# A change to a kernel

A Trainium2 kernel in Tile for eight cores. Each change is traced through the code before it is run; then its result is given, and at the end why.

## The inputs

From the reference program:

~~~python
kernel_name = 'mk_prb_d1_jaxref_r8_406f87'
~~~

The reference program's inputs, by name, type and shape, before any split over the cores:

~~~text
L0_attn_x: bfloat16 [16, 512, 128]
L0_attn_Wq: bfloat16 [128, 128]
L0_attn_bq: bfloat16 [128]
L0_attn_Wk: bfloat16 [128, 128]
L0_attn_bk: bfloat16 [128]
L0_attn_Wv: bfloat16 [128, 128]
L0_attn_bv: bfloat16 [128]
L0_attn_Wo: bfloat16 [128, 128]
L0_attn_bo: bfloat16 [128]
L0_ffn_Wm: bfloat16 [128, 128]
L0_ffn_bm: bfloat16 [128]
L0_ffn_expert_emb: bfloat16 [16, 16]
L0_ffn_W1: bfloat16 [16, 16, 64]
L0_ffn_b1: bfloat16 [16, 64]
L0_ffn_W2: bfloat16 [16, 64, 16]
L0_ffn_b2: bfloat16 [16, 16]
L0_ffn_Wo: bfloat16 [128, 128]
L0_ffn_bo: bfloat16 [128]
~~~

## The kernel

This version passes the check below.

~~~python
import contextlib
import numpy as np
import ml_dtypes
import concourse.bass as bass
import concourse.tile as tile
from concourse import mybir
from concourse.libnrt import (
    PhysicalAddress,
    get_dma_mask_from_physical,
    logical_to_physical_core_id,
)
dt = mybir.dt
AF = mybir.ActivationFunctionType
OP = mybir.AluOpType
AX = mybir.AxisListType
ENG = mybir.EngineType
BF, F32 = dt.bfloat16, dt.float32
NB = 2
T = 512
NT = 4
NEG = -1.0e9
BOUND = 75.0
SCALE = 8.0 ** -0.5
EPS = 1e-5
def input_shard_spec():
    return {"L0_attn_x": (("core_a", "core_b", "hbm"), None, None)}
def _consts():
    p = np.arange(128)
    f = np.zeros((128, 128 + 128 + 4 + 8), np.float32)
    f[:, 0:128] = np.eye(128)
    f[:, 128:256] = (p[:, None] // 8) == (p[None, :] // 8)
    for j in range(4):
        f[:, 256 + j] = ((p // 8) % 4) == j
    for v in range(2):
        own = ((p // 16) % 2) == v
        for eh in range(2):
            hit = ((p % 16) // 8) == eh
            f[:, 260 + v * 4 + eh * 2] = own & hit
            f[:, 260 + v * 4 + eh * 2 + 1] = np.where(own & ~hit, NEG, 0.0)
    g = np.zeros((128, 552), np.float32)
    g[:, 0:128] = np.eye(128)
    g[:, 128:256] = (p[:, None] // 16) == (p[None, :] // 16)
    g[:, 256:272] = (p[:, None] % 16) == np.arange(16)[None, :]
    g[:, 288:296] = (p[:, None] // 16) == np.arange(8)[None, :]
    for gq in range(2):
        for hl in range(4):
            for o in range(16):
                g[16 * (4 * gq + hl) + o, 296 + 128 * gq + 32 * hl + o] = 1
    return f, g.astype(ml_dtypes.bfloat16)
def kernel(tc, ins, outs):
    nc = tc.nc
    V, S, G, PE, SP = nc.vector, nc.scalar, nc.gpsimd, nc.tensor, nc.sync
    I = ins
    out = outs[0]
    cf_np, cb_np = _consts()
    cf_d = nc.inline_tensor(cf_np, name="const_f")
    cb_d = nc.inline_tensor(cb_np, name="const_b")
    ml_d = [nc.dram_tensor(f"ml_scratch{b}", [2, 2, 8, 4, T], BF) for b in range(NB)]
    mg_d = [nc.dram_tensor(f"mg_scratch{b}", [2, 2, 8, 4, T], BF) for b in range(NB)]
    t_d = [nc.dram_tensor(f"t_scratch{b}", [2, 16, 4, T], BF) for b in range(NB)]
    with contextlib.ExitStack() as st:
        const = st.enter_context(tc.sbuf_pool(name="const", bufs=1))
        work = st.enter_context(tc.sbuf_pool(name="work", bufs=1))
        psum = contextlib.ExitStack()
        ps = psum.enter_context(tc.tile_pool(name="ps", bufs=1, space=bass.MemoryType.PSUM))
        def ct(shape, d, name):
            return const.tile(shape, d, name=name)
        def wt(shape, d, name, tag=None, bufs=1):
            return work.tile(shape, d, name=name, tag=tag, bufs=bufs) if tag else work.tile(shape, d, name=name)
        def big(name):
            return ps.tile([128, 1024], F32, name=name, tag="s", bufs=3)
        def bank1(shape, d, name):
            if late:
                return late[0].tile(shape, d, name=name, tag="o", bufs=2)
            return ps.tile(shape, d, name=name, tag="m", bufs=1)
        late = []
        class Bank:
            def __init__(self):
                self.first = None
            def mm(self, o, a, b, **kw):
                i = PE.matmul(o, a, b, start=self.first is None, stop=True, skip_group_check=True, **kw)
                if self.first is None:
                    self.first = i
                return i
        pass
        pass
        x = [ct([128, NT, 128], BF, f"x{b}") for b in range(NB)]
        cf = ct([128, 268], F32, "cf")
        cb = ct([128, 552], BF, "cb")
        wq, wk, wv, wm, woa, wof = (ct([128, 128], BF, n) for n in ("wq", "wk", "wv", "wm", "woa", "wof"))
        bqc, bmc, bmp, bvc = (ct([128, 1], BF, n) for n in ("bqc", "bmc", "bmp", "bvc"))
        emb = ct([128, 16], BF, "emb")
        w1c = ct([128, 2, 64], BF, "w1c")
        w2c = ct([128, 8, 16], BF, "w2c")
        b1r = ct([128, 64], BF, "b1r")
        b2r = ct([128, 16], BF, "b2r")
        borow = ct([2, 128], BF, "borow")
        SP.dma_start(out=x[0][:], in_=I["L0_attn_x"][0].rearrange("(p n) c -> p n c", n=NT))
        S.dma_start(out=cf[:], in_=cf_d[:, :])
        SP.dma_start(out=x[1][:], in_=I["L0_attn_x"][1].rearrange("(p n) c -> p n c", n=NT))
        SP.dma_start(out=wk[:], in_=I["L0_attn_Wk"][:, :])
        SP.dma_start(out=wq[:], in_=I["L0_attn_Wq"][:, :])
        SP.dma_start(out=wm[:], in_=I["L0_ffn_Wm"][:, :])
        SP.dma_start(out=cb[:], in_=cb_d[:, :])
        for gq in range(2):
            SP.dma_start(
                out=bmp[64 * gq : 64 * gq + 64, :],
                in_=I["L0_ffn_bm"][64 * gq : 64 * gq + 64].rearrange("(h d) -> d h", h=4).unsqueeze(2),
            )
        SP.dma_start(out=bmc[:], in_=I["L0_ffn_bm"][:].unsqueeze(1))
        SP.dma_start(out=wv[:], in_=I["L0_attn_Wv"][:, :])
        SP.dma_start(out=emb[:], in_=I["L0_ffn_expert_emb"][:, :].unsqueeze(0).to_broadcast([8, 16, 16]))
        bq32, bm32 = ct([128, 1], F32, "bq32"), ct([128, 1], F32, "bm32")
        eps = ct([128, 1], F32, "eps")
        ones32 = ct([128, 1], F32, "ones32")
        ones2 = ct([2, 128], BF, "ones2")
        G.dma_start(out=bqc[:], in_=I["L0_attn_bq"][:].unsqueeze(1))
        G.memset(eps[:], EPS)
        G.memset(ones32[:], 1.0)
        va = ct([128, NB, 3, 4, 16, 9], BF, "va")
        ks = [ct([128, 4, 9, 64], BF, f"ks{b}") for b in range(NB)]
        def fixed(b):
            G.memset(ks[b][:, :, 1:9:3, :], 0.0)
            G.memset(va[:, b, 0, :, :, 8:9], 1.0)
            G.memset(va[64:128, b, 1, 1:4], 0.0)
            G.memset(va[0:64, b, 1, 1:4, :, 8:9], 1.0)
            G.memset(va[0:64, b, 2, 1:4], 0.0)
            G.memset(va[64:128, b, 2, 1:4, :, 8:9], 1.0)
        fixed(0)
        fixed(1)
        def small_loads():
            G.memset(ones2[:], 1.0)
            G.dma_start(out=bvc[:], in_=I["L0_attn_bv"][:].unsqueeze(1))
            G.dma_start(out=borow[0:1, :], in_=I["L0_attn_bo"][:].unsqueeze(0))
            G.dma_start(out=borow[1:2, :], in_=I["L0_ffn_bo"][:].unsqueeze(0))
            G.memset(b2p[:], 0.0)
        SP.dma_start(out=b1r[:], in_=I["L0_ffn_b1"][:, :].unsqueeze(0).to_broadcast([8, 16, 64]))
        SP.dma_start(out=b2r[:], in_=I["L0_ffn_b2"][:, :].unsqueeze(0).to_broadcast([8, 16, 16]))
        SP.dma_start(out=w1c[:], in_=I["L0_ffn_W1"].rearrange("(eh e) d i -> (e d) eh i", eh=2))
        for eh in range(2):
            SP.dma_start(
                out=w2c[64 * eh : 64 * eh + 64, :, :],
                in_=I["L0_ffn_W2"][8 * eh : 8 * eh + 8].rearrange("e i o -> i e o"),
            )
        SP.dma_start(out=woa[:], in_=I["L0_attn_Wo"][:, :])
        SP.dma_start(out=wof[:], in_=I["L0_ffn_Wo"][:, :])
        idf, hones, kmask = cf[:, 0:128], cf[:, 128:256], cf[:, 256:260]
        idb, bdm, rsel, hsel = cb[:, 0:128], cb[:, 128:256], cb[:, 256:288], cb[:, 288:296]
        xnT = [wt([128, T], BF, f"xnT{b}") for b in range(NB)]
        xnT32 = [wt([128, T], F32, f"xnT32{b}") for b in range(NB)]
        qx = [wt([128, 768], BF, f"qx{b}") for b in range(NB)]
        kc = [wt([128, T], BF, f"kc{b}") for b in range(NB)]
        km = [wt([128, 4, T], BF, f"km{b}") for b in range(NB)]
        okp = [wt([128, 1], F32, f"okp{b}") for b in range(NB)]
        xn = [wt([128, NT, 128], F32, f"xn{b}", "xn", 2) for b in range(NB)]
        mv = [wt([128, NT, 2], F32, f"mv{b}") for b in range(NB)]
        rstd = [wt([128, NT], F32, f"rstd{b}") for b in range(NB)]
        xp_, kp_, qp_, vp_ = {}, {}, {}, {}
        xt = wt([128, T], BF, "xt0", "cs", 2)
        S.preload_act_table_set("natural_log_exp_and_others")
        stt_ = [wt([128, NT, 6], F32, f"stt{b}") for b in range(NB)]
        def aggr(b):
            for n in range(NT):
                V.bn_aggr(out=mv[b][:, n, :], in_=stt_[b][:, n, :])
            S.activation(out=rstd[b][:], in_=mv[b][:, :, 1], func=AF.Ln, bias=eps[:])
            S.activation(out=rstd[b][:], in_=rstd[b][:], func=AF.Exp, scale=-0.5)
        def stats(b):
            for n in range(NT):
                V.bn_stats(out=stt_[b][:, n, :], in_=x[b][:, n, :])
            aggr(b)
        last_dve = [None]
        def norm(b):
            for n in range(NT):
                last_dve[0] = V.tensor_scalar(
                    out=xn[b][:, n, :], in0=x[b][:, n, :], scalar1=mv[b][:, n, 0:1], scalar2=rstd[b][:, n : n + 1],
                    op0=OP.subtract, op1=OP.mult,
                )
        def xpose(b):
            xp_[b] = bank1([128, T], F32, f"xp{b}")
            for n in range(NT):
                PE.transpose(xp_[b][:, 128 * n : 128 * n + 128], xn[b][:, n, :], idf)
        def xnt(b):
            V.tensor_copy(
                out=xnT[b][:].rearrange("c (p n) -> c n p", n=NT),
                in_=xp_[b][:].rearrange("c (n p) -> c n p", n=NT),
            )
        def xnt32(b, eng):
            (eng.copy if eng is S else eng.tensor_copy)(out=xnT32[b][:], in_=xp_[b][:])
        def first_qk():
            xp = [big("xp0_0"), big("xp0_1"), ps.tile([128, 128], F32, name="xp0_2", tag="o", bufs=1)]
            xp.append(bank1([128, 128], F32, "xp0_3"))
            qk = big("qk0")
            for n in range(NT):
                PE.transpose(xp[n][:, 0:128], xn[0][:, n, :], idf)
                S.copy(out=xt[:, 128 * n : 128 * n + 128], in_=xp[n][:, 0:128])
            for n in range(NT):
                c = slice(128 * n, 128 * n + 128)
                PE.matmul(qk[:, c], wk[:], xt[:, c], start=True, stop=True)
                PE.matmul(qk[:, T + 128 * n : T + 128 * n + 128], wq[:], xt[:, c], start=True, stop=True)
            kp_[0] = qk[:, 0:T].rearrange("c (n p) -> c p n", n=NT)
            qp_[0] = qk[:, T : 2 * T].rearrange("c (n m p) -> c m p n", n=NT, m=4)
            xp_[0] = xp
        def kproj(b):
            kp = bank1([128, T], F32, f"kp{b}")
            PE.matmul(kp[:], wk[:], xnT[b][:], start=True, stop=True)
            kp_[b] = kp[:].rearrange("c (p n) -> c p n", n=NT)
        def qproj(b):
            qp = bank1([128, T], F32, f"qp{b}")
            PE.matmul(qp[:], wq[:], xnT[b][:], start=True, stop=True)
            qp_[b] = qp[:].rearrange("c (m p n) -> c m p n", m=4, n=NT)
        ab = [wt([128, 2], F32, f"ab{b}") for b in range(NB)]
        def kevac(b):
            V.tensor_copy(out=kc[b][:].rearrange("c (p n) -> c p n", n=NT), in_=kp_[b])
        def kred(b):
            V.tensor_reduce(out=ab[b][:, 1:2], in_=kc[b][:], axis=AX.X, op=OP.max, apply_absolute_value=True)
        def qevac(b, eng):
            o = qx[b][:].rearrange("c (m t) -> c m t", m=4)[:, :, 0:128]
            o4 = o.rearrange("c m (p n) -> c m p n", n=NT)
            if eng is S:
                S.activation(out=o4, in_=qp_[b], func=AF.Identity, bias=bq32[:])
            else:
                V.tensor_scalar(out=o4, in0=qp_[b], scalar1=bq32[:], scalar2=None, op0=OP.add)
        def qred(b):
            o = qx[b][:].rearrange("c (m t) -> c m t", m=4)[:, :, 0:128]
            V.tensor_reduce(out=ab[b][:, 0:1], in_=o, axis=AX.XY, op=OP.max, apply_absolute_value=True)
        def kprod(b):
            abp = wt([128, 1], F32, f"abp{b}")
            V.tensor_tensor(out=abp[:], in0=ab[b][:, 0:1], in1=ab[b][:, 1:2], op=OP.mult)
            V.tensor_copy(
                out=qx[b][:].rearrange("p (m c) -> p m c", m=4)[:, 0:3, 128:192],
                in_=qx[b][:, 0:64].unsqueeze(1).to_broadcast([128, 3, 64]),
            )
            return abp
        def kbound(b, abp):
            bnd = bank1([128, 1], F32, f"bnd{b}")
            PE.matmul(bnd[:], hones, abp[:], start=True, stop=True)
            return bnd
        def kguard_a(b):
            return kbound(b, kprod(b))
        def kguard_b(b, bnd):
            V.tensor_scalar(out=okp[b][:], in0=bnd[:], scalar1=BOUND / SCALE, scalar2=None, op0=OP.is_le)
            kmo = wt([128, 4], F32, f"kmo{b}")
            V.tensor_scalar(out=kmo[:], in0=kmask, scalar1=okp[b][:], scalar2=None, op0=OP.mult)
            return kmo
        def kmasked(b, kmo, j, e1=None, e2=None):
            e1, e2 = e1 or V, e2 or V
            e1.tensor_scalar(
                out=km[b][:, j, :], in0=kc[b][:], scalar1=kmo[:, j : j + 1], scalar2=None, op0=OP.mult
            )
            o = ks[b][:, j].rearrange("p (c t) k -> p c t k", c=3)[:, :, 0:3:2, :]
            kv = kc[b][:, 64:448].rearrange("p (c t k) -> p c t k", c=3, t=2)
            e2.tensor_scalar(out=o, in0=kv, scalar1=kmo[:, j : j + 1], scalar2=None, op0=OP.mult)
        def vproj(b, part, eng):
            vevac(b, part, eng, vmm(b, part))
        def vmm(b, part):
            n = 4 if part == 0 else 3
            vp = bank1([128, n * 128], F32, f"vp{b}_{part}")
            for i in range(n):
                o = 128 * i + 64 * part
                PE.matmul(vp[:, 128 * i : 128 * i + 128], xnT[b][:, o : o + 128], wv[:], start=True, stop=True)
            return vp
        def vevac(b, part, eng, vp):
            n = 4 if part == 0 else 3
            vv = vp[:].rearrange("p (i h d) -> p i h d", i=n, h=16)
            cp = eng.copy if eng is S else eng.tensor_copy
            if part == 0:
                cp(out=va[:, b, 0, :, :, 0:8], in_=vv)
            else:
                cp(out=va[0:64, b, 1, 1:4, :, 0:8], in_=vv[0:64])
                cp(out=va[64:128, b, 2, 1:4, :, 0:8], in_=vv[64:128])
        OT = [wt([128, T], BF, f"OT{b}") for b in range(NB)]
        on = [wt([128, NT, 16, 8], BF, f"on{b}") for b in range(NB)]
        def scores(b, j, half):
            tl = [big(f"s{b}_{j}_{half}_{i}") for i in range(2)]
            def mm(c0, lhsT, q0, n, start=True, stop=True):
                for g in range(4):
                    r = slice(32 * g, 32 * g + 32)
                    c = 512 * (g % 2) + c0
                    PE.matmul(
                        tl[g // 2][:, c : c + n], lhsT[r], qx[b][r, q0 : q0 + n], start=start, stop=stop,
                        tile_position=(32 * g, 0),
                    )
            kj = km[b][:, j]
            kv = ks[b][:, j].rearrange("p t k -> p (t k)")
            def edges(c0, c):
                mm(c0, kv[:, 192 * c : 192 * c + 128], 192 * (c + 1), 64, True, False)
                mm(c0, kv[:, 192 * c + 64 : 192 * c + 192], 192 * c + 64, 64, False, True)
            if half == 0:
                mm(64, kj[:, 128:256], 128, 192)
                edges(0, 0)
                mm(320, kj[:, 256:384], 0, 64)
                edges(256, 1)
            else:
                mm(64, kj[:, 384:512], 512, 192)
                edges(0, 2)
                mm(256, kj[:, 256:384], 384, 128)
                mm(384, kj[:, 0:128], 0, 128)
            return tl
        WID = (384, 512)
        def exps(b, j, half, tl):
            res = []
            for i in range(2):
                p = wt([128, 2, 512], BF, f"p{b}_{j}_{half}_{i}", "p", 4)
                S.activation(
                    out=p[:, :, 0 : WID[half]], in_=tl[i][:].rearrange("p (h t) -> p h t", h=2)[:, :, 0 : WID[half]], func=AF.Exp,
                    scale=SCALE,
                )
                res.append(p)
            return res
        def pv(b, j, half, ps_, o, bank):
            pairs_ = ((1, 128),) if half == 0 else ((3, 128), (2, 256), (0, 384))
            edges_ = ((0, 0), (1, 256)) if half == 0 else ((2, 0),)
            for g in range(4):
                p = ps_[g // 2][:, g % 2]
                h = 4 * g + j
                for m, c in pairs_:
                    c0 = m * 36 + g * 9
                    bank.mm(o[:, c0 : c0 + 9], p[:, c : c + 128], va[:, b, 0, m, h, :])
                for e, c in edges_:
                    c0 = 144 + g * 81 + e * 27
                    bank.mm(o[:, c0 : c0 + 27], p[:, c : c + 128], va[:, b, :, e + 1, h, :])
        def finish_group(b, j, o):
            ov = o[:, 0:144].rearrange("p (n h d) -> p n h d", n=NT, h=4)
            ev = o[:, 144:468].rearrange("p (h c d) -> p h c d", h=4, c=3)
            osb = wt([128, NT, 4, 9], F32, f"osb{b}_{j}", "osb", 2)
            V.tensor_copy(out=osb[:], in_=ov)
            ds = wt([64, 4, 9], F32, f"ds{b}_{j}", "ds", 2)
            V.tensor_reduce(
                out=ds[:], in_=ev[64:128, :, :, 0:9].rearrange("p h c d -> p h d c"), axis=AX.X, op=OP.add,
            )
            V.tensor_tensor(
                out=osb[0:64, 1:4], in0=osb[0:64, 1:4], in1=ev[0:64, :, :, 9:18].rearrange("p h c d -> p c h d"),
                op=OP.add,
            )
            V.tensor_tensor(
                out=osb[64:128, 0:3], in0=osb[64:128, 0:3],
                in1=ev[0:64, :, :, 18:27].rearrange("p h c d -> p c h d"), op=OP.add,
            )
            V.tensor_tensor(out=osb[0:64, 0], in0=osb[0:64, 0], in1=ds[:], op=OP.add)
            rs = wt([128, NT, 4], F32, f"rs{b}_{j}", "rs", 2)
            V.reciprocal(out=rs[:], in_=osb[:, :, :, 8])
            V.tensor_tensor(
                out=on[b][:].rearrange("p n (g j) d -> p n g j d", j=4)[:, :, :, j],
                in0=osb[:, :, :, 0:8], in1=rs[:].unsqueeze(3).to_broadcast([128, NT, 4, 8]), op=OP.mult,
            )
        def finish_batch(b, pool):
            otp = pool.tile([128, T], BF, name=f"otp{b}", tag="o", bufs=1 if pool is ps else 2)
            for n in range(NT):
                PE.transpose(otp[:, 128 * n : 128 * n + 128], on[b][:, n].rearrange("p h d -> p (h d)"), idb)
            V.tensor_copy(out=OT[b][:], in_=otp[:])
        bd = ct([128, 8, 16], BF, "bd")
        bd2 = bd[:].rearrange("p h e -> p (h e)")
        wmT = ct([128, 128], BF, "wmT")
        wmp = ct([128, 128], BF, "wmp")
        we = ct([128, 128], F32, "we")
        trep = wt([128, NB, 8, T], BF, "trep")
        mlr, mgr = {}, {}
        wop = ct([128, 2, 128], BF, "wop")
        mb = ct([128, 2, 2, 64], BF, "mb")
        b2p = ct([128, 2, 4, 32], BF, "b2p")
        cbs = ct([128, 128], F32, "cbs")
        xr = [wt([128, NT, 128], F32, f"xr{b}", "xn", 2) for b in range(NB)]
        ohT = [wt([128, 2, T], BF, f"ohT{b}") for b in range(NB)]
        gT = [wt([128, T], BF, f"gT{b}") for b in range(NB)]
        lp_, oh_, ml_, mg_, g_ = {}, {}, {}, {}, {}
        def wmt():
            G.tensor_tensor(
                out=bd[:], in0=bdm.rearrange("p (h e) -> p h e", h=8),
                in1=emb[:].unsqueeze(1).to_broadcast([128, 8, 16]), op=OP.mult,
            )
            wtp = big("wtp")[:].bitcast(BF)[:, 0:128]
            PE.transpose(wtp, wm[:], idb)
            V.tensor_copy(out=wmT[:], in_=wtp)
        def wmperm():
            V.tensor_copy(
                out=wmp[:].rearrange("c (g d h) -> c g d h", g=2, d=16),
                in_=wm[:].rearrange("c (g h d) -> c g d h", g=2, h=4),
            )
            V.tensor_copy(out=bm32[:], in_=bmp[:])
        def wemb():
            wep = bank1([128, 128], F32, "wep")
            PE.matmul(wep[:], wmT[:], bd2, start=True, stop=True)
            S.copy(out=we[:], in_=wep[:])
        def tproj(b, xin, eng, tp):
            PE.matmul(tp[:], wmp[:], xin, start=True, stop=True)
            tT = wt([128, T], BF, f"tT{b}", "tT", 1) if 0 else wt([128, T], BF, f"tT{b}")
            if eng is S:
                S.activation(out=tT[:], in_=tp[:], func=AF.Identity, bias=bm32[:])
            else:
                V.tensor_scalar(out=tT[:], in0=tp[:], scalar1=bm32[:], scalar2=None, op0=OP.add)
            SP.dma_start(out=t_d[b].ap().rearrange("g d h t -> (g d h) t"), in_=tT[:])
            for gq in range(2):
                SP.dma_start(
                    out=trep[:, b, 4 * gq : 4 * gq + 4].rearrange("p h t -> p (h t)"),
                    in_=t_d[b][gq].rearrange("d h t -> d (h t)").unsqueeze(0).to_broadcast([8, 16, 4 * T]),
                )
        NH = NT * 8
        def logits_mm(b, lp, ns=range(NT)):
            for n in ns:
                PE.matmul(lp[:, n], bmc[:].to_broadcast([128, 128]), bd2, start=True, stop=False)
                PE.matmul(lp[:, n], xnT32[b][:, 128 * n : 128 * n + 128], we[:], start=False, stop=True)
        def logits_evac(b, lp):
            L = wt([128, NH, 16], F32, f"L{b}", "L", 1)
            V.tensor_copy(out=L[:].rearrange("p a e -> p (a e)"), in_=lp.rearrange("p n c -> p (n c)"))
            lp_[b] = L[:]
        def bc(t):
            return t[:].unsqueeze(2).to_broadcast([128, NH, 16])
        mlr_, mgr_ = (
            [wt([128, 4, T], BF, f"{name}{i}") for i in range(n)] for name, n in (("mlr", 5), ("mgr", 8))
        )
        def top(b):
            L = lp_[b]
            m1, m2 = (wt([128, NH], F32, f"{n}{b}") for n in ("m1", "m2"))
            oh1, oh2 = (wt([128, NH, 16], BF, f"{n}{b}") for n in ("oh1", "oh2"))
            L2 = wt([128, NH, 16], F32, f"L2{b}", "L2", 1)
            D = wt([128, NH, 16], F32, f"D{b}", "D", 1)
            g2 = wt([128, NH], F32, f"g2{b}")
            ml = wt([128, NT, 2, 64], BF, f"ml{b}", "ml", 1)
            oh_[b], ml_[b] = (oh1, oh2), ml
            def low(k, eng):
                ohv = oh_[b][k][:].rearrange("p (n g h) e -> p n g e h", n=NT, g=2)
                mlv = ml[:].rearrange("p n k (g e h) -> p n k g e h", g=2, e=8)
                for gq in range(2):
                    eng.tensor_tensor(
                        out=mlv[:, :, k, gq], in0=ohv[:, :, gq, 0:8], in1=ohv[:, :, gq, 8:16], op=OP.add
                    )
            def second():
                V.scalar_tensor_tensor(
                    out=L2[:].rearrange("p a e -> p (a e)"), in0=oh1[:].rearrange("p a e -> p (a e)"), scalar=-1e30,
                    in1=L.rearrange("p a e -> p (a e)"), op0=OP.mult, op1=OP.add,
                )
                (V if b else G).tensor_tensor(out=D[:], in0=L2[:], in1=bc(m1), op=OP.subtract)
            def exps_():
                S.activation(out=D[:], in_=D[:], func=AF.Exp)
                S.activation(out=g2[:], in_=g2[:], func=AF.Exp)
            return {
                "m1": lambda: V.tensor_reduce(out=m1[:], in_=L, axis=AX.X, op=OP.max),
                "oh1": lambda: V.tensor_tensor(out=oh1[:], in0=L, in1=bc(m1), op=OP.is_equal),
                "second": second,
                "low0": lambda: low(0, V if b else G),
                "m2": lambda: V.tensor_reduce(out=m2[:], in_=L2[:], axis=AX.X, op=OP.max),
                "oh2": lambda: V.tensor_tensor(out=oh2[:], in0=L2[:], in1=bc(m2), op=OP.is_equal),
                "gap": lambda: V.tensor_tensor(out=g2[:], in0=m2[:], in1=m1[:], op=OP.subtract),
                "low1": lambda: low(1, V),
                "exps": exps_,
                "gates": lambda: gates(b, D, g2),
            }
        def replicate(b, dst, d, src, bufs):
            SP.dma_start(out=d[b].ap().rearrange("k g e h t -> (k g e h) t"), in_=src)
            for k in range(2):
                for gq in range(2):
                    t = dst[b, gq, k] = bufs[(4 * b + 2 * k + gq) % len(bufs)]
                    SP.dma_start(
                        out=t[:].rearrange("p h t -> p (h t)"),
                        in_=d[b][k, gq].rearrange("e h t -> e (h t)").unsqueeze(1).to_broadcast([8, 16, 4 * T]),
                    )
        def flip(tp, src, i):
            for n in range(NT):
                PE.transpose(tp[:, i, 128 * n : 128 * n + 128], src(n), idb)
        fl_ = {}
        def ml_pe(b):
            tp = fl_["ml", b] = bank1([128, 1, T], BF, f"mlp{b}")
            flip(tp, lambda n: ml_[b][:, n].rearrange("p k c -> p (k c)"), 0)
        def ml_flip(b):
            mlT = wt([128, T], BF, f"mlT{b}")
            tp = fl_["ml", b]
            V.tensor_copy(out=mlT[:], in_=tp[:, 0])
            replicate(b, mlr, ml_d, mlT[:], mlr_)
        def gates(b, D, g2):
            ssum, g1 = (wt([128, NH], F32, f"{n}{b}") for n in ("ssum", "g1"))
            V.tensor_reduce(out=ssum[:], in_=D[:], axis=AX.X, op=OP.add)
            V.tensor_scalar(out=ssum[:], in0=ssum[:], scalar1=1.0, scalar2=None, op0=OP.add)
            V.reciprocal(out=g1[:], in_=ssum[:])
            V.tensor_tensor(out=g2[:], in0=g2[:], in1=g1[:], op=OP.mult)
            mg = wt([128, NT, 2, 64], BF, f"mg{b}", "mg", 1)
            gsum = wt([128, NH, 16], BF, f"gsum{b}", "L" if b else "gsum", 1)
            gt2 = wt([128, NH, 16], BF, f"gt2{b}", "gt2", 1)
            for k, g in enumerate((g1, g2)):
                gv = g[:].rearrange("p (n g h) -> p n g h", n=NT, g=2)
                for gq in range(2):
                    sl = slice(32 * gq, 32 * gq + 32)
                    G.tensor_tensor(
                        out=mg[:, :, k, sl].rearrange("p n (e h) -> p n e h", e=8),
                        in0=ml_[b][:, :, k, sl].rearrange("p n (e h) -> p n e h", e=8),
                        in1=gv[:, :, gq].unsqueeze(2).to_broadcast([128, NT, 8, 4]), op=OP.mult,
                    )
            G.tensor_tensor(out=gsum[:], in0=oh_[b][0][:], in1=bc(g1), op=OP.mult)
            G.tensor_tensor(out=gt2[:], in0=oh_[b][1][:], in1=bc(g2), op=OP.mult)
            G.tensor_tensor(out=gsum[:], in0=gsum[:], in1=gt2[:], op=OP.add)
            mg_[b], g_[b] = mg, gsum
        def mg_pe(b):
            tp = fl_["mg", b] = bank1([128, 1, T], BF, f"mgp{b}")
            flip(tp, lambda n: mg_[b][:, n].rearrange("p k c -> p (k c)"), 0)
        def mg_flip(b):
            mgT = wt([128, T], BF, f"mgT{b}")
            tp = fl_["mg", b]
            V.tensor_copy(out=mgT[:], in_=tp[:, 0])
            replicate(b, mgr, mg_d, mgT[:], mgr_)
        def oh_pe(b):
            tp = fl_["oh", b] = bank1([128, 2, T], BF, f"ohp{b}")
            for k in range(2):
                flip(tp, lambda n: oh_[b][k][:, 8 * n : 8 * n + 8].rearrange("p h e -> p (h e)"), k)
        def oh_flip(b):
            V.tensor_copy(out=ohT[b][:], in_=fl_["oh", b][:])
        def g_flip(b):
            tp = bank1([128, 1, T], BF, f"gp{b}")
            flip(tp, lambda n: g_[b][:, 8 * n : 8 * n + 8].rearrange("p h e -> p (h e)"), 0)
            V.tensor_copy(out=gT[b][:], in_=tp[:, 0])
        def expert_weights():
            for v in range(2):
                for eh in range(2):
                    c0 = 260 + v * 4 + eh * 2
                    V.tensor_scalar(
                        out=mb[:, v, eh, :], in0=b1r[:], scalar1=cf[:, c0 : c0 + 1], scalar2=cf[:, c0 + 1 : c0 + 2],
                        op0=OP.mult, op1=OP.add,
                    )
        def expert_out():
            for gq in range(2):
                G.tensor_tensor(
                    out=b2p[:, gq, :, 0:16], in0=b2r[:].unsqueeze(1).to_broadcast([128, 4, 16]),
                    in1=hsel[:, 4 * gq : 4 * gq + 4].unsqueeze(2).to_broadcast([128, 4, 16]), op=OP.mult,
                )
            wp = bank1([128, 2, 128], F32, "wp")
            for gq in range(2):
                PE.matmul(wp[:, gq], cb[:, 296 + 128 * gq : 424 + 128 * gq], wof[:], start=True, stop=True)
            V.tensor_copy(out=wop[:], in_=wp[:])
        def residual():
            cbp = bank1([128, 128], F32, "cbp")
            PE.matmul(cbp[:], bvc[:].to_broadcast([128, 128]), woa[:], start=True, stop=False)
            PE.matmul(cbp[:], ones2[:], borow[:], start=False, stop=True)
            V.tensor_copy(out=cbs[:], in_=cbp[:])
            for b in range(NB):
                G.tensor_tensor(
                    out=xr[b][:], in0=x[b][:], in1=cbs[:].unsqueeze(1).to_broadcast([128, NT, 128]), op=OP.add,
                )
        attention_order = tc.manual_schedule(engines={ENG.PE, ENG.Activation, ENG.DVE})
        order = contextlib.ExitStack()
        order.enter_context(attention_order)
        stats(0)
        V.tensor_copy(out=bq32[:], in_=bqc[:])
        norm(0)
        first_qk()
        for n in range(NT):
            V.bn_stats(out=stt_[1][:, n, :], in_=x[1][:, n, :])
        kevac(0)
        kred(0)
        aggr(1)
        qevac(0, S)
        qred(0)
        for n in range(NT):
            S.copy(out=xnT32[0][:, 128 * n : 128 * n + 128], in_=xp_[0][n][:, 0:128])
        bnd = kguard_a(0)
        wmperm()
        wmt()
        kmo0 = kguard_b(0, bnd)
        tproj(0, xt[:], S, ps.tile([128, T], F32, name="tp0", tag="o", bufs=1))
        kmasked(0, kmo0, 0)
        wep = bank1([128, 128], F32, "wep")
        PE.matmul(wep[:], wmT[:], bd2, start=True, stop=True)
        S.copy(out=we[:], in_=wep[:])
        V.tensor_copy(
            out=xnT[0][:].rearrange("c (p n) -> c n p", n=NT), in_=xt[:].rearrange("c (n p) -> c n p", n=NT)
        )
        cur = scores(0, 0, 0)
        v0 = vmm(0, 0)
        kmasked(0, kmo0, 1)
        norm(1)
        small_loads()
        W = {}
        flag = ct([1, 1], dt.int32, "flag")
        def put(k, f):
            def g():
                W[k] = f()
            return g
        def steps(b, *names):
            def f():
                for n in names:
                    W["top", b][n]()
            return f
        def okflag():
            V.tensor_scalar(
                out=flag[:], in0=W["okn"][:], scalar1=NB * 128 - 0.5, scalar2=None, op0=OP.is_ge
            )
        def okcount():
            okn = W["okn"] = bank1([1, 1], F32, "okn")
            for b in range(NB):
                PE.matmul(okn[:], okp[b][:], ones32[:], start=b == 0, stop=b == NB - 1)
        def logits(b, ns=range(NT)):
            if 0 in ns:
                W["lp", b] = bank1([128, NT, 128], F32, f"lp{b}")
            lp = W["lp", b]
            logits_mm(b, lp, ns)
            if NT - 1 in ns:
                lp_[b] = lp[:].rearrange("p n (h e) -> p (n h) e", e=16)
                W["top", b] = top(b)
        def km_(b, j, *e):
            return lambda: kmasked(b, W["kmo", b], j, *e)
        W["kmo", 0] = kmo0
        pre = {
            0: [lambda: vevac(0, 0, S, v0), lambda: vproj(0, 1, V)],
            1: [lambda: xpose(1)],
            2: [lambda: kproj(1)],
            3: [lambda: qproj(1)],
            5: [put("bnd", lambda: kbound(1, W["abp"]))],
            6: [put("v0", lambda: vmm(1, 0))],
            7: [put("v1", lambda: vmm(1, 1))],
            8: [lambda: logits(0, (0, 1))],
            9: [lambda: logits(0, (2, 3))],
            12: [okcount],
            13: [lambda: ml_pe(0)],
            14: [lambda: oh_pe(0)],
        }
        mid = {
            0: [km_(0, 2, V, G), km_(0, 3, V, G)],
            1: [lambda: xnt(1), lambda: xnt32(1, V)],
            2: [lambda: kevac(1), lambda: kred(1)],
            3: [lambda: qevac(1, V)],
            5: [put(("kmo", 1), lambda: kguard_b(1, W["bnd"])), km_(1, 0), km_(1, 1, G, G), km_(1, 2, G, G), km_(1, 3, G, G)],
            6: [lambda: vevac(1, 0, S, W["v0"])],
            7: [lambda: vevac(1, 1, V, W["v1"])],
            10: [steps(0, "second")],
            11: [steps(0, "m2")],
            12: [okflag, steps(0, "exps")],
            13: [lambda: ml_flip(0)],
            14: [lambda: oh_flip(0)],
            15: [expert_weights],
        }
        end = {
            3: [lambda: qred(1), put("abp", lambda: kprod(1))],
            9: [steps(0, "m1", "oh1", "low0")],
            11: [steps(0, "oh2", "gap", "low1")],
            13: [steps(0, "gates")],
            15: [lambda: mg_pe(0), lambda: mg_flip(0)],
        }
        groups = [(b, j) for b in range(NB) for j in range(4)]
        for i, (b, j) in enumerate(groups):
            o = ps.tile([128, 468], F32, name=f"o{b}_{j}", tag="o", bufs=1)
            bank = Bank()
            for half in range(2):
                h = 2 * i + half
                p = exps(b, j, half, cur)
                if h < 15:
                    cur = scores(*groups[(h + 1) // 2], (h + 1) % 2)
                for f in pre.get(h, ()):
                    f()
                pv(b, j, half, p, o, bank)
                for f in mid.get(h, ()):
                    f()
            finish_group(b, j, o)
            for f in end.get(2 * i + 1, ()):
                f()
        safe = nc.values_load(
            flag[0:1, 0:1], engines=(ENG.PE, ENG.Activation, ENG.DVE, ENG.Pool, ENG.SP), min_val=0, max_val=1
        )
        order.close()
        def safe_attention(b):
            for j in range(4):
                V.tensor_scalar(
                    out=km[b][:, j, :], in0=kc[b][:], scalar1=kmask[:, j : j + 1], scalar2=None, op0=OP.mult
                )
            for m in range(4):
                mk = wt([128, T], F32, f"mk{b}_{m}", "L", 1)
                V.memset(mk[:], -1e30)
                V.memset(mk[0:64, max(128 * m - 64, 0) : 128 * m + 128 if m else T], 0.0)
                V.memset(mk[64:128, 128 * m : min(128 * m + 192, T)], 0.0)
                for h in range(16):
                    g = h // 4
                    r = slice(32 * g, 32 * g + 32)
                    sp = pf.tile([128, T], F32, name=f"fs{b}_{m}_{h}", tag="pre", bufs=4)
                    PE.matmul(
                        sp[:, 0:T], qx[b][r, 192 * m : 192 * m + 128], km[b][r, h % 4, :], start=True, stop=True,
                        tile_position=(32 * g, 0),
                    )
                    sm = wt([128, T], F32, f"fm{b}_{m}_{h}", "L2", 1)
                    mx = wt([128, 1], F32, f"fx{b}_{m}_{h}", "fx", 2)
                    V.tensor_tensor(out=sm[:], in0=sp[:, 0:T], in1=mk[:], op=OP.add)
                    V.tensor_reduce(out=mx[:], in_=sm[:], axis=AX.X, op=OP.max)
                    V.tensor_scalar(out=mx[:], in0=mx[:], scalar1=-SCALE, scalar2=None, op0=OP.mult)
                    pm = wt([128, T], BF, f"fp{b}_{m}_{h}", "hid", 5)
                    S.activation(out=pm[:], in_=sm[:], func=AF.Exp, scale=SCALE, bias=mx[:])
                    pt = pf.tile([128, T], BF, name=f"ft{b}_{m}_{h}", tag="pre", bufs=4)
                    for i in range(4):
                        PE.transpose(pt[:, 128 * i : 128 * i + 128], pm[:, 128 * i : 128 * i + 128], idb)
                    ptb = wt([128, T], BF, f"fb{b}_{m}_{h}", "hid", 5)
                    V.tensor_copy(out=ptb[:], in_=pt[:])
                    fo = pf.tile([128, 9], F32, name=f"fo{b}_{m}_{h}", tag="o", bufs=2)
                    for i in range(4):
                        PE.matmul(
                            fo[:], ptb[:, 128 * i : 128 * i + 128], va[:, b, 0, i, h, :], start=i == 0, stop=i == 3
                        )
                    rs = wt([128, 1], F32, f"fr{b}_{m}_{h}", "fr", 2)
                    V.reciprocal(out=rs[:], in_=fo[:, 8:9])
                    V.tensor_scalar(
                        out=on[b][:, m, h, :], in0=fo[:, 0:8], scalar1=rs[:], scalar2=None, op0=OP.mult
                    )
        units = [(b, th, k) for b in range(NB) for th in range(2) for k in range(2)]
        NU = len(units)
        Z = {}
        zbuf = [wt([128, 8, 256], BF, f"z{i}") for i in range(4)]
        def make_z(i):
            b, th, k = units[i]
            z = Z[i] = zbuf[i % 4]
            ts = slice(256 * th, 256 * th + 256)
            for gq in range(2):
                (V if i in (1, 5) else G).tensor_tensor(
                    out=z[:, 4 * gq : 4 * gq + 4], in0=mlr[b, gq, k][:, :, ts],
                    in1=trep[:, b, 4 * gq : 4 * gq + 4, ts], op=OP.mult,
                )
        every = ct([128, 8, NB, T], BF, "every")
        ot = [ct([128, NT, 128], BF, f"ot{b}") for b in range(NB)]
        comb_, HID, GE, PRE = {}, {}, {}, {}
        def mask_mm(i):
            b, th, k = units[i]
            ts = slice(256 * th, 256 * th + 256)
            banks = [Bank() for _ in range(4)]
            pre = PRE[i] = [pf.tile([128, 512], F32, name=f"pre{i}_{g}", tag="pre", bufs=4) for g in range(4)]
            for v in range(2):
                for g in range(4):
                    banks[g].mm(
                        pre[g][:, 256 * v : 256 * v + 256],
                        mb[32 * g : 32 * g + 32, v].rearrange("p e i -> p (e i)"),
                        ohT[b][32 * g : 32 * g + 32, k, ts], tile_position=(32 * g, 0),
                    )
            return banks
        def w1_mm(i, g, banks):
            banks[g].mm(
                PRE[i][g][:], w1c[:].rearrange("p e i -> p (e i)"),
                Z[i][:, 2 * g : 2 * g + 2].rearrange("p h t -> p (h t)"),
            )
            h = HID[i, g] = wt([128, 512], BF, f"hid{i}_{g}", "hid", 5)
            S.activation(out=h[:], in_=PRE[i][g][:], func=AF.Gelu)
        def w2_mm(i, g):
            b, th, k = units[i]
            e = pf.tile([128, 512], F32, name=f"eo{i}_{g}", tag="eo", bufs=2)[:]
            PE.matmul(e, w2c[:].rearrange("p e o -> p (e o)"), HID[i, g][:], start=True, stop=True)
            t = GE[i, g] = wt([128, 2, 256], BF, f"ge{i}_{g}", "ge", 8)
            V.tensor_tensor(
                out=t[:], in0=e.rearrange("p (h t) -> p h t", h=2),
                in1=mgr[b, g // 2, k][:, 2 * (g % 2) : 2 * (g % 2) + 2, 256 * th : 256 * th + 256], op=OP.mult,
            )
        def comb_mm(i):
            b, th, k = units[i]
            if k == 0:
                comb_[b, th] = (pf.tile([128, 2, 256], F32, name=f"comb{b}_{th}", tag="o", bufs=2), Bank())
            comb, bank = comb_[b, th]
            if k == 0:
                for gq in range(2):
                    bank.mm(
                        comb[:, gq], b2p[:, gq].rearrange("p h o -> p (h o)"), gT[b][:, 256 * th : 256 * th + 256],
                    )
            for gq in range(2):
                for hl in range(4):
                    bank.mm(
                        comb[32 * hl : 32 * hl + 32, gq], rsel, GE[i, 2 * gq + hl // 2][:, hl % 2],
                        tile_position=(0, 32 * hl),
                    )
        def out_chunk(b, th):
            comb, _ = comb_[b, th]
            cs = wt([128, T], BF, f"cs{b}_{th}", "cs", 2)[:].rearrange("p (q t) -> p q t", q=2)
            S.copy(out=cs, in_=comb[:])
            fin = pf.tile([128, 2, 128], F32, name=f"fin{b}_{th}", tag="o", bufs=2)
            otv = OT[b][:].rearrange("c (p n) -> c n p", n=NT)
            for n in range(2):
                PE.matmul(fin[:, n], otv[:, 2 * th + n], woa[:], start=True, stop=False)
                for gq in range(2):
                    PE.matmul(
                        fin[:, n], cs[:, gq, 128 * n : 128 * n + 128], wop[:, gq], start=False, stop=gq == 1,
                    )
            sl = slice(2 * th, 2 * th + 2)
            V.tensor_tensor(out=ot[b][:, sl], in0=fin[:], in1=xr[b][:, sl], op=OP.add)
        psum.close()
        pf = st.enter_context(tc.tile_pool(name="pf", bufs=1, space=bass.MemoryType.PSUM))
        late.append(pf)
        sends = [(0, 0, 4), (1, 0, 2), (1, 2, 4)]
        with tc.collective(replica_groups=[list(range(8))], shared_outs=[every[:]], sems=len(sends)) as cc:
            def send(si):
                b, n0, n1 = sends[si]
                cols = slice(128 * n0, 128 * n1)
                ov = out[:, :, :].rearrange("(r b) (p n) c -> p b r (n c)", b=NB, n=NT)
                src = ot[b][:].rearrange("p n c -> p (n c)")[:, cols]
                for arm in tc.SwitchCoreId([ENG.Pool, ENG.SP], n=128):
                    r = arm.logical % 8
                    node = arm.logical - r
                    def phys(q):
                        return logical_to_physical_core_id(node + q, arm.node_id_4, trn_type="TRN2")
                    dst = phys(0)
                    if r:
                        pa = PhysicalAddress.from_phys(dst, node_id=arm.node_id_4)
                        cc.remote_dma(
                            every[:, r, b, cols], src, remote_sem=cc.sems[si],
                            pid=pa.pnc, routing_id=pa.rid, dma_engine_mask=get_dma_mask_from_physical(phys(r), dst),
                        )
                    else:
                        SP.dma_start(out=ov[:, b, 0, cols], in_=src)
                        if si == 0:
                            cc.wait_entry_barrier(synchronizes=[every[:]])
                        inc = sum(bin(get_dma_mask_from_physical(phys(q), dst)).count("1") for q in range(1, 8))
                        cc.wait_inc(cc.sems[si], inc, acquire=[every[:, :, b, cols]])
                        SP.dma_start(out=ov[:, b, 1:8, cols], in_=every[:, 1:8, b, cols])
            def experts():
                logits(1)
                make_z(2)
                steps(1, "m1", "oh1", "second", "m2", "gap", "exps")()
                expert_out()
                banks = mask_mm(0)
                for g in range(4):
                    w1_mm(0, g, banks)
                for i in range(NU):
                    if i + 1 < NU:
                        banks = mask_mm(i + 1)
                    for g in range(4):
                        if i + 1 < NU:
                            w1_mm(i + 1, g, banks)
                        w2_mm(i, g)
                    if i == 0:
                        steps(1, "oh2", "low0", "low1", "gates")()
                        make_z(3)
                        g_flip(0)
                    elif i == 1:
                        ml_pe(1)
                        ml_flip(1)
                        mg_pe(1)
                        mg_flip(1)
                        tproj(1, xnT[1][:].rearrange("c (p n) -> c n p", n=NT), S, bank1([128, T], F32, "tp1"))
                        finish_batch(0, pf)
                        finish_batch(1, pf)
                        residual()
                    elif i == 2:
                        oh_pe(1)
                        oh_flip(1)
                        g_flip(1)
                    if i + 4 < NU:
                        if i + 4 == 5:
                            make_z(4)
                        if i + 4 > 4:
                            make_z(i + 4)
                    if i:
                        comb_mm(i - 1)
                        b, th, k = units[i - 1]
                        if k:
                            out_chunk(b, th)
                comb_mm(NU - 1)
                out_chunk(1, 1)
            for i in range(2):
                make_z(i)
            with tc.manual_schedule(engines={ENG.PE, ENG.Activation, ENG.DVE, ENG.Pool}):
                with tc.If(safe > 0, preferred_fallthrough_block=True) as guard:
                    experts()
                with guard.Else():
                    for b in range(NB):
                        safe_attention(b)
                    experts()
            for i in range(len(sends)):
                send(i)
~~~

## The check

Each version is built for the chip and then run in the instruction-level simulator with its race detector on. The run must end, and the outputs must be finite and agree with the reference within bounds. A version can fail by a data race, a semaphore race, a deadlock, NaN or inf, wrong values, a read of memory that it has not written, or a refusal by the build. The simulator fills memory that was never written with NaN and refuses most reads of bytes that still belong to an earlier tile. Tile gives a tile its slot at its first write; tiles of one tag take their slots in the order in which the code first writes them, while other ready work may be reordered; a deadlock over slots is found when the kernel is built.

## Change 1, to the kernel above

~~~diff
--- before.py
+++ after.py
@@ -368,9 +368,11 @@
                 out=bd[:], in0=bdm.rearrange("p (h e) -> p h e", h=8),
                 in1=emb[:].unsqueeze(1).to_broadcast([128, 8, 16]), op=OP.mult,
             )
-            wtp = big("wtp")[:].bitcast(BF)[:, 0:128]
+            w = big("wfold")
+            wtp = w[:].bitcast(BF)[:, 0:128]
             PE.transpose(wtp, wm[:], idb)
             V.tensor_copy(out=wmT[:], in_=wtp)
+            return w
         def wmperm():
             V.tensor_copy(
                 out=wmp[:].rearrange("c (g d h) -> c g d h", g=2, d=16),
@@ -437,7 +439,7 @@
                 "m1": lambda: V.tensor_reduce(out=m1[:], in_=L, axis=AX.X, op=OP.max),
                 "oh1": lambda: V.tensor_tensor(out=oh1[:], in0=L, in1=bc(m1), op=OP.is_equal),
                 "second": second,
-                "low0": lambda: low(0, V if b else G),
+                "low0": lambda: low(0, V),
                 "m2": lambda: V.tensor_reduce(out=m2[:], in_=L2[:], axis=AX.X, op=OP.max),
                 "oh2": lambda: V.tensor_tensor(out=oh2[:], in0=L2[:], in1=bc(m2), op=OP.is_equal),
                 "gap": lambda: V.tensor_tensor(out=g2[:], in0=m2[:], in1=m1[:], op=OP.subtract),
@@ -550,18 +552,20 @@
         for n in range(NT):
             S.copy(out=xnT32[0][:, 128 * n : 128 * n + 128], in_=xp_[0][n][:, 0:128])
         bnd = kguard_a(0)
+        w = wmt()
         wmperm()
-        wmt()
+        PE.matmul(w[:, 512:640], wmT[:], bd2, start=True, stop=True)
+        S.copy(out=we[:], in_=w[:, 512:640])
         kmo0 = kguard_b(0, bnd)
-        tproj(0, xt[:], S, ps.tile([128, T], F32, name="tp0", tag="o", bufs=1))
         kmasked(0, kmo0, 0)
-        wep = bank1([128, 128], F32, "wep")
-        PE.matmul(wep[:], wmT[:], bd2, start=True, stop=True)
-        S.copy(out=we[:], in_=wep[:])
         V.tensor_copy(
             out=xnT[0][:].rearrange("c (p n) -> c n p", n=NT), in_=xt[:].rearrange("c (n p) -> c n p", n=NT)
         )
+        tproj(0, xt[:], S, bank1([128, T], F32, "tp0"))
+        lp0 = ps.tile([128, NT, 128], F32, name="lp0", tag="o", bufs=1)
+        logits_mm(0, lp0, (0, 1))
         cur = scores(0, 0, 0)
+        logits_mm(0, lp0, (2, 3))
         v0 = vmm(0, 0)
         kmasked(0, kmo0, 1)
         norm(1)
@@ -596,41 +600,46 @@
         def km_(b, j, *e):
             return lambda: kmasked(b, W["kmo", b], j, *e)
         W["kmo", 0] = kmo0
+        def levac():
+            L = wt([128, NH, 16], F32, "L0", "L", 1)
+            S.copy(out=L[:].rearrange("p a e -> p (a e)"), in_=lp0[:].rearrange("p n c -> p (n c)"))
+            lp_[0] = L[:]
+            W["top", 0] = top(0)
         pre = {
-            0: [lambda: vevac(0, 0, S, v0), lambda: vproj(0, 1, V)],
+            0: [levac, lambda: vevac(0, 0, S, v0), lambda: vproj(0, 1, V)],
             1: [lambda: xpose(1)],
             2: [lambda: kproj(1)],
             3: [lambda: qproj(1)],
             5: [put("bnd", lambda: kbound(1, W["abp"]))],
             6: [put("v0", lambda: vmm(1, 0))],
             7: [put("v1", lambda: vmm(1, 1))],
-            8: [lambda: logits(0, (0, 1))],
-            9: [lambda: logits(0, (2, 3))],
-            12: [okcount],
-            13: [lambda: ml_pe(0)],
-            14: [lambda: oh_pe(0)],
+            8: [okcount],
+            10: [lambda: ml_pe(0)],
+            11: [lambda: logits(1, (0, 1))],
+            12: [lambda: logits(1, (2, 3))],
+            15: [lambda: oh_pe(0)],
         }
         mid = {
             0: [km_(0, 2, V, G), km_(0, 3, V, G)],
             1: [lambda: xnt(1), lambda: xnt32(1, V)],
             2: [lambda: kevac(1), lambda: kred(1)],
             3: [lambda: qevac(1, V)],
-            5: [put(("kmo", 1), lambda: kguard_b(1, W["bnd"])), km_(1, 0), km_(1, 1, G, G), km_(1, 2, G, G), km_(1, 3, G, G)],
-            6: [lambda: vevac(1, 0, S, W["v0"])],
+            4: [steps(0, "m1", "oh1")],
+            5: [put(("kmo", 1), lambda: kguard_b(1, W["bnd"])), km_(1, 0)],
+            6: [steps(0, "second"), km_(1, 1, G, G), km_(1, 2, G, G), km_(1, 3, G, G), lambda: vevac(1, 0, S, W["v0"])],
             7: [lambda: vevac(1, 1, V, W["v1"])],
-            10: [steps(0, "second")],
-            11: [steps(0, "m2")],
-            12: [okflag, steps(0, "exps")],
-            13: [lambda: ml_flip(0)],
-            14: [lambda: oh_flip(0)],
-            15: [expert_weights],
+            8: [steps(0, "oh2", "gap", "low0", "low1"), okflag],
+            10: [lambda: ml_flip(0)],
+            11: [expert_weights],
+            12: [steps(0, "exps"), steps(1, "m1")],
+            13: [steps(1, "oh1"), steps(0, "gates")],
+            15: [lambda: oh_flip(0)],
         }
         end = {
             3: [lambda: qred(1), put("abp", lambda: kprod(1))],
-            9: [steps(0, "m1", "oh1", "low0")],
-            11: [steps(0, "oh2", "gap", "low1")],
-            13: [steps(0, "gates")],
-            15: [lambda: mg_pe(0), lambda: mg_flip(0)],
+            7: [steps(0, "m2")],
+            13: [steps(1, "second", "m2", "gap")],
+            15: [steps(1, "exps"), lambda: mg_pe(0), lambda: mg_flip(0)],
         }
         groups = [(b, j) for b in range(NB) for j in range(4)]
         for i, (b, j) in enumerate(groups):
@@ -659,7 +668,7 @@
                     out=km[b][:, j, :], in0=kc[b][:], scalar1=kmask[:, j : j + 1], scalar2=None, op0=OP.mult
                 )
             for m in range(4):
-                mk = wt([128, T], F32, f"mk{b}_{m}", "L", 1)
+                mk = xnT32[0]
                 V.memset(mk[:], -1e30)
                 V.memset(mk[0:64, max(128 * m - 64, 0) : 128 * m + 128 if m else T], 0.0)
                 V.memset(mk[64:128, 128 * m : min(128 * m + 192, T)], 0.0)
@@ -671,7 +680,7 @@
                         sp[:, 0:T], qx[b][r, 192 * m : 192 * m + 128], km[b][r, h % 4, :], start=True, stop=True,
                         tile_position=(32 * g, 0),
                     )
-                    sm = wt([128, T], F32, f"fm{b}_{m}_{h}", "L2", 1)
+                    sm = xnT32[1]
                     mx = wt([128, 1], F32, f"fx{b}_{m}_{h}", "fx", 2)
                     V.tensor_tensor(out=sm[:], in0=sp[:, 0:T], in1=mk[:], op=OP.add)
                     V.tensor_reduce(out=mx[:], in_=sm[:], axis=AX.X, op=OP.max)
@@ -798,9 +807,7 @@
                         cc.wait_inc(cc.sems[si], inc, acquire=[every[:, :, b, cols]])
                         SP.dma_start(out=ov[:, b, 1:8, cols], in_=every[:, 1:8, b, cols])
             def experts():
-                logits(1)
                 make_z(2)
-                steps(1, "m1", "oh1", "second", "m2", "gap", "exps")()
                 expert_out()
                 banks = mask_mm(0)
                 for g in range(4):
~~~

### Trace

1. Hunks in order.
- `wmt`: the big tile is now `wfold` (PSUM tag "s", two banks) and is returned; the transpose still uses its first bank.
- `low0`: both batches on DVE.
- Prologue: `wmt` before `wmperm`; the `we` product goes to `w[:, 512:640]`; `tp0` moves from tag "o" to "m"; `wep` is gone; new `lp0` in tag "o"; logits of batch 0 sit around `scores(0, 0, 0)`.
- Loop tables: new `levac` copies `lp0` to `L0` (SBUF tag "L"); batch 1's logits and top steps move into the loop; `okcount`, `ml_pe`, `oh_pe` and `gates` move.
- `safe_attention`: `mk` and `sm` become `xnT32[0]` and `xnT32[1]`.
- `experts`: `logits(1)` and its early top steps are removed.

2. `wfold`. Tag "s" has three slots, held by `xp0_0`, `xp0_1` and `qk0`. Does the transpose overwrite live data? `qk0` is last read by `qevac(0, S)`, issued earlier, so its release orders the write. The transpose fills bf16 columns 0..127, bytes 0..255 of the first bank. Columns 512:640 in fp32 are bytes 2048..2559, the start of the second bank. One matmul with `start=True` clears bits in that bank only. A 128-column fp32 output stays within one bank.

3. Order around `we`. DVE: `kprod`, `wmT` copy, `wmp`, `bm32`, `kguard_b`. PE: `bnd`, transpose, `we` product. The product waits for `wmT`, which waits only for the transpose; `bnd` waits for `abp`, earlier on DVE. No cycle. `tproj` reads `wmp` and `bm32`, both written by `wmperm` before it. `we` is written by `S.copy(out=we[:], in_=w[:, 512:640])` before `logits_mm` reads it.

4. Tag "m", one bank, in first-write order: `xp0_3`, `bnd0`, `tp0`, `vp0_0`, `vp0_1`, `xp1`, `kp1`, `qp1`, `bnd1`, `vp1_0`, `vp1_1`, `okn`, `mlp0`, `lp1`, `ohp0`, `mgp0`. Does any first write come before the predecessor's last read in an in-order queue?
- `tp0` follows `kguard_b`, the last reader of `bnd0`. `vp0_0` follows the ACT read in `tproj`.
- `vp0_1` in pre 0 follows `vevac(0, 0, S, v0)` in the same list.
- `okn` in pre 8 follows `vevac(1, 1, V, ...)` in mid 7, and `okflag` in mid 8 reads it.
- `mlp0` is written in pre 10 and read in mid 10, then `lp1` opens in pre 11.
- `lp1` is read by `m1` (mid 12), `oh1` (mid 13) and `second` (end 13). The next user is `oh_pe(0)` in pre 15. No other `bank1` call lies in h=13 or h=14, since the old `ml_pe` entry 13 is removed and the old `oh_pe` entry 14 has moved to 15.
- `ohp0` is read in mid 15, before `mg_pe(0)` in end 15.

Every hand-over points backward in program order.

5. Tag "o", one bank: `xp0_2`, `lp0`, `o0_0`. `xp0_2` is freed by the third `xnT32` copy. `o0_0` is called before pre 0, but a slot comes at first write, in `pv(0,0,0)`, after `levac`. Could PE stall behind it? At h=0 ACT runs `exps(0,0,0)`, then `levac`. `exps` needs only `scores(0,0,0)`; `scores(0,0,1)` needs the third "s" slot and one freed by that same `exps`. The `lp0` matmuls of n=2,3 precede `vmm` on PE. The chain ends, and `pv` starts after `levac`.

6. `lp0` accumulation. Each n runs `start=True`, then `start=False`, before the next n starts. By the Trainium skill's PSUM page, `first_mm` clears bits over the whole bank but not the data, so n=1's start harms only an open group, and n=0 is closed. The scores between n=1 and n=2 write "s" banks: rows g=0..3 go to `tl[g // 2]`, column 512*(g%2), one bank per row group. Values match the old logits: same `bmc`, `bd2`, `we` and `xnT32[0]`, the latter filled for all n before.

7. Top steps, batch 0. `top(0)` runs in pre 0, so `W["top", 0]` exists at mid 4. `L0` is now SBUF; `second` reads `oh1` and `L`, both from partition 0. Trips: m1, oh1 at mid 4; second at mid 6; m2 at end 7; oh2, gap, low0, low1 at mid 8; ml at 10; exps mid 12; gates mid 13. Each input is made earlier. `low0` on DVE precedes `low1`, and `ml_pe` comes at pre 10.

8. Top steps, batch 1. `xnT32[1]` is written in mid 1, well before pre 11. `logits(1, (0, 1))` creates the tile; `(2, 3)` reaches NT-1=3 and sets `lp_[1]` and `W["top", 1]`, before mid 12. Is GpSimd handed PSUM? Only `m1`, `oh1` and the first line of `second` read `L`, all on V; the D subtraction reads `L2` and `m1`. `second` has one PSUM operand, `in1`. The rule that GpSimd cannot reach PSUM is kept.

9. One-slot tags. D: `D0` is last read by `V.tensor_reduce(out=ssum...)` in mid 13; `D1` is first written at end 13. L2: `L2_0` is last read by oh2 in mid 8 (and the GpSimd subtraction); `L2_1` comes at end 13. "ml": `ml1` is first written inside the branches, after gates(0). "L": `L0`, then `gsum1`. A hazard would be `L2_1` living across the branch while the safe path takes tag "L2"; `sm = xnT32[1]` removes that use, and `mk = xnT32[0]` frees "L".

10. Are the `xnT32` tiles free in the Else arm? `xnT32[0]` is last read by the prologue logits and `xnT32[1]` by pre 12; `experts` no longer calls `logits`, and `tproj(1)` uses `xnT[1]`. Shapes are [128, 512] fp32, equal to the old tiles. DVE memset after the PE reads is a tracked dependency.

11. `experts`. oh2, low0, low1 and gates for batch 1 read `L2_1`, `m2`, `D1`, `g2`. `exps` at end 15 finishes D and g2 before the branch. Both arms trace these, and `g2` is multiplied in place only in the arm that runs. `ml1`, created outside and first written inside, is treated like `xr`, which also has a shared tag; its predecessor is finished in either arm.

12. Masks and flag. `km_(1, 1..3)` move to mid 6; first use is `scores(1, 1, 0)`, issued at h=9, and `km_(1,0)` in mid 5 precedes `scores(1, 0, 0)` issued at h=7. `okp[1]` is written in mid 5, before `okcount` in pre 8. `expert_weights` at mid 11 needs only `b1r` and `cf`. SBUF does not grow: "L" and "L2" stay at 2 KiB.

13. Weighing. No fault found. The riskiest new access is `lp0` sharing the single "o" bank with `o0_0`; `levac` as the first item of pre 0, before `pv`, closes it. Next is `lp1` holding "m" over h=11 to 13, closed by `second` at end 13. The forecast is that the build completes and the outputs match.

Verdict before the run: it passes the check (chance of passing: 87 in 100).

### Result

The version passed the check.

## Why change 1 passed

A near version deadlocked:

~~~text
concourse.bass_interp.DeadlockException: Deadlock detected!
Tile D1_1061 (needed by I-1137, InstTensorTensor from kernel.py::434) is waiting for a slot of tag 'D' of pool 'work' (bufs=1); all of that tag's slots are held by D0_389.
If the tiles on a line above must be live at the same time, raise bufs= for their tag or give some of them another tag.
Core 0, ins I-1138, InstTensorReduce from kernel.py::443 deadlocked waiting for instruction I-1137, InstTensorTensor from kernel.py::434 to start in instruction I-1138
Core 0, ins I-1139, InstTensorTensor from kernel.py::445 deadlocked waiting for instruction I-1138, InstTensorReduce from kernel.py::443 to complete in instruction I-1139
[cut]
~~~

From that version to this one:

~~~diff
--- before.py
+++ after.py
@@ -633,6 +633,5 @@
             11: [expert_weights],
             12: [steps(0, "exps"), steps(1, "m1")],
-            13: [steps(1, "oh1")],
-            14: [steps(0, "gates")],
+            13: [steps(1, "oh1"), steps(0, "gates")],
             15: [lambda: oh_flip(0)],
         }
@@ -670,5 +669,5 @@
                 )
             for m in range(4):
-                mk = wt([128, T], F32, f"mk{b}_{m}", "L", 1)
+                mk = xnT32[0]
                 V.memset(mk[:], -1e30)
                 V.memset(mk[0:64, max(128 * m - 64, 0) : 128 * m + 128 if m else T], 0.0)
@@ -682,5 +681,5 @@
                         tile_position=(32 * g, 0),
                     )
-                    sm = wt([128, T], F32, f"fm{b}_{m}_{h}", "L2", 1)
+                    sm = xnT32[1]
                     mx = wt([128, 1], F32, f"fx{b}_{m}_{h}", "fx", 2)
                     V.tensor_tensor(out=sm[:], in0=sp[:, 0:T], in1=mk[:], op=OP.add)
~~~

The easiest place to break is tag "D", which has one slot. `D0` is last read in `gates(0)` by `V.tensor_reduce(out=ssum[:], in_=D[:], ...)`. `D1` is first written by the subtraction in `second`, on DVE for batch 1, in `13: [steps(1, "second", "m2", "gap")]` of `end`. DVE is in the `tc.manual_schedule`, so it keeps the written order.

The line `13: [steps(1, "oh1"), steps(0, "gates")]` of `mid` puts that last read before `finish_group` and `end`, so the slot comes free first. In the near version `gates` stood in `mid` 14, after `end` 13. The message says just this: `D1_1061` wants the slot held by `D0_389`, and I-1138, then I-1139, wait behind I-1137. The release depended on a later instruction of the same ordered queue.

The rule is from the code (`"D", 1`) and the message: a tile of a one-slot tag cannot be first written ahead of its predecessor's last read in one fixed order.

The `sm` hunk likely prevents the same kind of fault: `L2_1` is read by `oh2` in `experts()`, after `safe_attention` would want tag "L2". Not run separately. `mk` on "L" shows no such conflict, since `L0` is finished.

On a chip. No chip run of this version is shown, and a pass in the simulator leaves that open.

The trace in hindsight. The forecast was right. Step 9 decided it: `D0` last read in mid 13, `D1` first written at end 13, and the tag "L2" use removed by `sm = xnT32[1]`. Step 13 ranks `lp0` in tag "o" as riskiest, whereas the near run broke on "D", which step 9 had closed. The pass settles that the slot hand-overs of steps 4, 5 and 9 build. Step 11 compares `ml1` with `xr` instead of closing on a line of its own; the build settles that doubt too. Whether the Else arm's arithmetic was exercised is not shown.

To carry over. When steps are moved between places of a manually ordered queue, check for each one-slot tag that the old tile's last read comes before the new tile's first write, including reads left inside a later branch.
